# A change to a kernel

A Trainium2 kernel in Tile for eight cores. Each change is traced through the code before it is run; then its result is given, and at the end why.

## The inputs

From the reference program:

~~~python
kernel_name = 'mk_xattn_ffn_d2_seqx_r4_0787e5'
~~~

The reference program's inputs, by name, type and shape, before any split over the cores:

~~~text
x: bfloat16 [2, 1024, 256]
ctx_1024: bfloat16 [2, 77, 256]
L0_xattn_Wq: bfloat16 [256, 16, 64]
L0_xattn_Wk: bfloat16 [256, 16, 64]
L0_xattn_Wv: bfloat16 [256, 16, 64]
L0_xattn_scale_q: bfloat16 [64]
L0_xattn_scale_k: bfloat16 [64]
L0_xattn_Wo: bfloat16 [16, 64, 256]
L0_xattn_bo: bfloat16 [256]
L0_ffn_router_w: bfloat16 [256, 8]
L0_ffn_w_in: bfloat16 [8, 256, 256]
L0_ffn_b_in: bfloat16 [8, 256]
L0_ffn_w_out: bfloat16 [8, 256, 256]
L0_ffn_b_out: bfloat16 [8, 256]
L1_xattn_W: bfloat16 [256, 512]
L1_xattn_b: bfloat16 [256]
L1_ffn_router_w: bfloat16 [8, 256]
L1_ffn_router_b: bfloat16 [8]
L1_ffn_w1: bfloat16 [8, 1024, 256]
L1_ffn_b1: bfloat16 [8, 1024]
L1_ffn_w2: bfloat16 [8, 256, 1024]
L1_ffn_b2: bfloat16 [8, 256]
~~~

## The kernel

This version passes the check below.

~~~python
import concourse.bass as bass
import concourse.tile as tile
from concourse import mybir
BF = mybir.dt.bfloat16
F32 = mybir.dt.float32
ALU = mybir.AluOpType
ACT = mybir.ActivationFunctionType
AX = mybir.AxisListType
P = 128
NT = 2
TOK = 256
D = 256
NH = 16
DH = 64
NK = 77
E = 8
EPS_LN = 1e-5
EPS_RMS = 1e-6
GROUPS = [list(range(8))]
def input_shard_spec():
    all8 = ("core_a", "core_b", "hbm")
    return {
        "x": ("core_a", ("core_b", "hbm"), None),
        "ctx_1024": ("core_a", None, None),
        "L1_ffn_w1": (all8, None, None),
        "L1_ffn_w2": (all8, None, None),
    }
class Need:
    def __init__(self, *keys, on="pe", behind=None, slack=0.0, hold=0.0, guard=None, **res):
        self.keys, self.res, self.on = keys, res, on
        self.behind, self.slack, self.hold, self.guard = behind, slack, hold, guard
class Cost:
    def __init__(self, pe=0.0, act=0.0, dve=0.0, pool=0.0, lat=0.0, key=None, rel=None):
        self.pe, self.act, self.dve, self.pool, self.lat = pe, act, dve, pool, lat
        self.key, self.rel = key, rel or {}
class Sched:
    def __init__(self, res):
        self.streams, self.done = [], {}
        self.res = {k: [0.0] * n for k, n in res.items()}
        self.clk = dict(pe=0.0, act=0.0, dve=0.0, pool=0.0)
    def add(self, prio, gen, ready=0.0):
        self.streams.append([prio, len(self.streams), ready, gen, next(gen)])
    def ready(self, s):
        t = s[2]
        if s[4].guard and not s[4].guard():
            return None
        for k in s[4].keys:
            if k not in self.done:
                return None
            t = max(t, self.done[k])
        if s[4].behind:
            t = max(t, self.clk[s[4].behind] - s[4].slack)
        for r, n in s[4].res.items():
            free = sorted(self.res[r])
            if len(free) < n:
                return None
            t = max(t, free[n - 1])
        return t
    def run(self):
        while self.streams:
            cand = []
            for s in self.streams:
                r = self.ready(s)
                if r is not None:
                    cand.append([max(r, self.clk[s[4].on]), s[0], s[1], s])
            if not cand:
                assert all(s[4].guard for s in self.streams), [
                    (s[3].__name__, s[4].keys, s[4].res) for s in self.streams if not s[4].guard
                ]
                return
            for c in cand:
                if c[3][4].hold and c[1] >= 28:
                    for d in cand:
                        if d[1] < 20 and c[0] < d[0] < c[0] + c[3][4].hold:
                            c[0] = d[0] + 0.01
            now, _, _, s = min(cand, key=lambda c: c[:3])
            for r, n in s[4].res.items():
                self.res[r] = sorted(self.res[r])[n:]
            if s[4].on == "pe" and now > self.clk["pe"] + 0.4:
                self.awake(now - self.clk["pe"] - 0.3)
                self.clk["pe"] = now - 0.3
            c = next(s[3])
            t = now
            if c.pe:
                t = self.clk["pe"] = now + c.pe
                t += 0.1
            for e in ("act", "dve", "pool"):
                w = getattr(c, e)
                if w:
                    t = self.clk[e] = max(t, self.clk[e]) + w
                    t += 0.06
            t += c.lat
            for r, n in c.rel.items():
                self.res[r] += [t] * n
            if c.key is not None:
                self.done[c.key] = t
            s[2] = t
            try:
                s[4] = next(s[3])
            except StopIteration:
                self.streams.remove(s)
def kernel(tc, ins, outs):
    nc = tc.nc
    from contextlib import ExitStack
    with ExitStack() as ctx:
        const = ctx.enter_context(tc.tile_pool(name="const", bufs=1))
        work = ctx.enter_context(tc.tile_pool(name="work", bufs=2))
        small = ctx.enter_context(tc.tile_pool(name="small", bufs=4))
        hpool = ctx.enter_context(tc.tile_pool(name="hpool", bufs=4))
        psum = ctx.enter_context(
            tc.tile_pool(name="psum", bufs=7, space=bass.MemoryType.PSUM)
        )
        idle = ctx.enter_context(
            tc.tile_pool(name="idle", bufs=1, space=bass.MemoryType.PSUM)
        )
        def ps(shape, dt=F32):
            return psum.tile(shape, dt, tag="ps", name="ps")
        nc.scalar.preload_act_table_set("abs_reciprocal_sqrt_and_small")
        wake = const.tile([P, 2 * P], BF, name="wake")
        nc.vector.memset(wake[:], 0.0)
        ident = const.tile([P, P], BF, name="ident")
        nc.gpsimd.memset(ident[:], 1.0)
        nc.gpsimd.affine_select(
            out=ident[:], in_=ident[:], compare_op=ALU.is_equal, fill=0.0, base=0,
            pattern=[[-1, P]], channel_multiplier=1,
        )
        negh = const.tile([P, 1], F32, name="negh")
        nc.vector.memset(negh[:], -0.5)
        epsr = const.tile([P, 1], F32, name="epsr")
        nc.vector.memset(epsr[:], EPS_RMS)
        ones64 = const.tile([P, P], BF, name="ones64")
        nc.vector.memset(ones64[:], 0.0)
        nc.vector.memset(ones64[0:64, 0:64], 1.0)
        nc.vector.memset(ones64[64:128, 64:128], 1.0)
        inv128 = const.tile([P, P], BF, name="inv128")
        nc.vector.memset(inv128[:], 1.0 / 128)
        onesc = const.tile([P, 1], BF, name="onesc")
        nc.vector.memset(onesc[:], 1.0)
        kTb = const.tile([P, 8, 2, NK], BF, name="kTb")
        nc.vector.memset(kTb[:], 0.0)
        v1 = const.tile([NK, NH, DH + 1], BF, name="v1")
        nc.vector.memset(v1[:, :, DH:DH + 1], 1.0)
        def load_w(name, eng, view, shape):
            t = const.tile(shape, BF, name=name)
            eng.dma_start(out=t[:], in_=view)
            return t
        def qkv_view(name):
            return ins[name][:, :, :].rearrange("(p k) h e -> p k (h e)", k=2)
        wi_v = ins["L0_ffn_w_in"][:, :, :].rearrange("e (p k) h -> p e k h", k=2)
        wo_v = ins["L0_ffn_w_out"][:, :, :].rearrange("e (p m) d -> p e m d", m=2)
        xs = load_w("xs", nc.sync, ins["x"][0, :, :].rearrange("(t p) d -> p t d", p=P), [P, NT, D])
        cs = load_w("cs", nc.scalar, ins["ctx_1024"][0, :, :], [NK, D])
        sqk = const.tile([64, 2], BF, name="sqk")
        for i, nm in enumerate(("L0_xattn_scale_q", "L0_xattn_scale_k")):
            nc.scalar.dma_start(out=sqk[:, i:i + 1], in_=ins[nm][:].unsqueeze(1))
        wk = load_w("wk", nc.sync, qkv_view("L0_xattn_Wk"), [P, 2, 1024])
        wq = load_w("wq", nc.sync, qkv_view("L0_xattn_Wq"), [P, 2, 1024])
        wv = load_w("wv", nc.sync, qkv_view("L0_xattn_Wv"), [P, 2, 1024])
        w1n = load_w(
            "w1n", nc.sync,
            ins["L1_ffn_w1"][0, :, :].rearrange("(p j) d -> p j d", j=8), [P, 8, D],
        )
        w2n = load_w(
            "w2n", nc.sync,
            ins["L1_ffn_w2"][0, :, :].rearrange("(q p) h -> p q h", p=P), [P, 2, 1024],
        )
        wo = load_w(
            "wo", nc.sync,
            ins["L0_xattn_Wo"][:, :, :].rearrange("h e d -> (h e) d").rearrange("(c p) d -> p c d", p=P),
            [P, 8, D],
        )
        lw = load_w(
            "lw", nc.sync, ins["L1_xattn_W"][:, :].rearrange("(q p) d -> p q d", p=P), [P, 2, 512]
        )
        win, wout = [], []
        for q in range(2):
            win.append(load_w(f"win{q}", nc.sync, wi_v[:, 4 * q:4 * q + 4], [P, 4, 2, D]))
            wout.append(load_w(f"wout{q}", nc.sync, wo_v[:, 4 * q:4 * q + 4], [P, 4, 2, D]))
        sel = const.tile([P, 8, NK], BF, name="sel")
        xnT = const.tile([P, 2, TOK], BF, name="xnT")
        cT = const.tile([P, 2, NK], BF, name="cT")
        qnT = const.tile([P, 8, TOK], BF, name="qnT")
        mts = [[const.tile([P, P], BF, name=f"mt{t}{h}") for h in range(2)] for t in range(NT)]
        for t in range(NT):
            for h in range(2):
                nc.gpsimd.memset(mts[t][h][:], 0.0)
        mT = [const.tile([P, TOK], BF, name=f"mT{h}") for h in range(2)]
        PT = const.tile([NK, 8, 2, TOK], BF, name="PT")
        x1 = const.tile([P, NT, D], F32, name="x1")
        x1T = [const.tile([P, 2, P], BF, name=f"x1T{t}") for t in range(NT)]
        x2 = const.tile([P, NT, D], F32, name="x2")
        x2b = const.tile([P, NT, D], F32, name="x2b")
        x3 = const.tile([P, NT, D], F32, name="x3")
        x3T = const.tile([P, 2, TOK], BF, name="x3T")
        x4 = const.tile([P, NT, D], F32, name="x4")
        yb = [const.tile([P, D], BF, name=f"yb{t}") for t in range(NT)]
        binT = const.tile([P, 2, E], F32, name="binT")
        b1T = const.tile([P, 8, E], F32, name="b1T")
        rw1 = const.tile([P, 2, E], BF, name="rw1")
        lwT = const.tile([P, 4, D], BF, name="lwT")
        mb = const.tile([P, 2, P], BF, name="mb")
        sc = const.tile([P, 1], F32, name="sc")
        sc2 = const.tile([P, 2], F32, name="sc2")
        twice = const.tile([64, 2, 64], BF, name="twice")
        nc.vector.tensor_copy(out=twice[:], in_=ident[0:64, 0:64].unsqueeze(1).to_broadcast([64, 2, 64]))
        wsrc = [const.tile([P, 8, P], BF, name=f"wsrc{i}") for i in range(4)]
        wall = [const.tile([P, 8, 1024], BF, name=f"wall{i}") for i in range(4)]
        S = Sched(dict(ps=7, rms=3, h0=16, h1=6, h2=3))
        wps = idle.tile([P, 2 * P], F32, name="wps")
        def awake(us):
            for _ in range(int(us / 0.22)):
                nc.tensor.matmul(wps[:], lhsT=wake[:, 0:P], rhs=wake[:], start=True, stop=True)
        S.awake = awake
        for k, t in dict(
            x=2.3, ctx=2.5, wk=4.3, wq=5.9, sqk=5.9, wv=7.5, w1n=9.1, w2n=10.7, wo=12.6,
            lw=13.4, win0=17.0, win1=20.0, p0=26.0, p1=32.0, p2=38.0, p3=44.0,
        ).items():
            S.done[k] = t
        def layernorm(xin, keep=None):
            yield Need(on="dve", hold=0.35)
            st = small.tile([P, 6], F32, name="st")
            nc.vector.bn_stats(out=st[:], in_=xin)
            if keep is not None:
                nc.scalar.copy(out=keep, in_=xin)
            mv = small.tile([P, 2], F32, name="mv")
            nc.vector.bn_aggr(out=mv[:], in_=st[:])
            ve = small.tile([P, 1], F32, name="ve")
            nc.vector.tensor_scalar_add(out=ve[:], in0=mv[:, 1:2], scalar1=EPS_LN)
            rs = small.tile([P, 1], F32, name="rs")
            nc.gpsimd.tensor_tensor(out=rs[:], in0=ve[:], in1=negh[:], op=ALU.pow)
            yield Cost(dve=0.75, pool=0.6, lat=0.1)
            yield Need(on="dve", hold=0.35)
            xn = work.tile([P, D], BF, name="xn", bufs=3)
            nc.vector.tensor_scalar(
                out=xn[:], in0=xin, scalar1=mv[:, 0:1], scalar2=rs[:],
                op0=ALU.subtract, op1=ALU.mult,
            )
            yield Cost(dve=0.3)
            return xn
        def transpose_x(xn, dst, strided, key, rel=0):
            yield Need(ps=1)
            pt = ps([P, 2, P], BF)
            for k in range(2):
                src = xn[:].rearrange("p (a k) -> p k a", k=2)[:, k] if strided else xn[:, k * P:(k + 1) * P]
                nc.tensor.transpose(pt[:, k, :], src, ident[:])
            nc.vector.tensor_copy(out=dst, in_=pt[:])
            yield Cost(pe=0.12, dve=0.2, rel=dict(ps=1 + rel), key=key)
        small_in = {}
        def s_load():
            yield Need("xnT0", "xnT1", on="pool")
            bob = load_w("bob", nc.gpsimd, ins["L0_xattn_bo"][:].partition_broadcast(P), [P, D])
            rw0 = load_w(
                "rw0", nc.gpsimd,
                ins["L0_ffn_router_w"][:, :].rearrange("(p k) e -> p k e", k=2), [P, 2, E],
            )
            binr = load_w("binr", nc.gpsimd, ins["L0_ffn_b_in"][:, :], [E, D])
            bout = load_w("bout", nc.gpsimd, ins["L0_ffn_b_out"][:, :], [E, D])
            rw1r = load_w("rw1r", nc.gpsimd, ins["L1_ffn_router_w"][:, :], [E, D])
            b1r = load_w("b1r", nc.gpsimd, ins["L1_ffn_b1"][:, :], [E, 1024])
            b2r = load_w("b2r", nc.gpsimd, ins["L1_ffn_b2"][:, :], [E, D])
            lbb = load_w("lbb", nc.gpsimd, ins["L1_xattn_b"][:].partition_broadcast(P), [P, D])
            rb1 = load_w("rb1", nc.gpsimd, ins["L1_ffn_router_b"][:].partition_broadcast(P), [P, E])
            small_in.update(bob=bob, rw0=rw0, binr=binr, bout=bout, rw1r=rw1r, b1r=b1r, b2r=b2r, lbb=lbb, rb1=rb1)
            yield Cost(pool=9.0, lat=4.5, key="smalls")
        def s_x(t):
            yield Need("x", on="dve")
            yield Cost()
            xn = yield from layernorm(xs[:, t, :])
            yield from transpose_x(xn, xnT[:, :, t * P:(t + 1) * P], True, f"xnT{t}")
        def s_c():
            yield Need("ctx", ps=1)
            pt = ps([P, 2, 80], BF)
            for k in range(2):
                nc.tensor.transpose(
                    pt[:, k, 0:NK], cs[:].rearrange("n (a k) -> n k a", k=2)[:, k], ident[0:NK, 0:NK]
                )
            nc.vector.tensor_copy(out=cT[:], in_=pt[:, :, 0:NK])
            yield Cost(pe=0.12, dve=0.15, rel=dict(ps=1), key="cT")
            yield Need("smalls", ps=1)
            mp = ps([P, 2])
            for k in range(2):
                nc.tensor.matmul(
                    mp[:, k:k + 1], lhsT=cs[:, k * P:(k + 1) * P], rhs=onesc[0:NK, :], start=True, stop=True
                )
            nc.vector.tensor_scalar(
                out=mb[:], in0=mp[:].unsqueeze(2).to_broadcast([P, 2, P]), scalar1=1.0 / NK, scalar2=None,
                op0=ALU.mult,
            )
            yield Cost(pe=0.1, dve=0.4, rel=dict(ps=1), key="mb")
        def s_sel():
            yield Need("xnT0", "xnT1", on="dve")
            nc.vector.tensor_scalar(
                out=sel[:], in0=ident[:, 0:8].unsqueeze(2).to_broadcast([P, 8, NK]),
                scalar1=-1.0, scalar2=None, op0=ALU.mult,
            )
            yield Cost(dve=0.39, key="sel")
        def s_sc():
            yield Need("sqk", ps=1)
            pt = ps([P, 2])
            nc.tensor.matmul(pt[:], lhsT=twice[:].rearrange("p a e -> p (a e)"), rhs=sqk[:], start=True, stop=True)
            nc.vector.tensor_scalar(
                out=sc2[:], in0=pt[:], scalar1=0.3535533905932738, scalar2=None, op0=ALU.mult
            )
            nc.vector.tensor_tensor(out=sc[:], in0=sc2[:, 0:1], in1=sc2[:, 1:2], op=ALU.mult)
            yield Cost(pe=0.05, dve=0.3, rel=dict(ps=1), key="sc")
        def inv_rms(src, shape):
            n = shape[1] * shape[2]
            sq = work.tile(shape, BF, name="sq", bufs=3)
            nc.scalar.activation(out=sq[:], in_=src, func=ACT.Square)
            return sq
        def inv_rms2(sq, shape):
            sp = ps(shape)
            nc.tensor.matmul(sp[:], lhsT=ones64[:], rhs=sq[:], start=True, stop=True)
            rr = work.tile(shape, F32, name="rr", bufs=3)
            nc.scalar.activation(
                out=rr[:], in_=sp[:], func=ACT.Abs_reciprocal_sqrt, scale=1.0 / DH, bias=epsr[:]
            )
            return rr
        def s_q(t, g):
            tok = slice(t * P, (t + 1) * P)
            yield Need(f"xnT{t}", "wq", ps=2, rms=1)
            qp = ps([P, 4, P])
            for i in range(4):
                c = 4 * g + i
                for k in range(2):
                    nc.tensor.matmul(
                        qp[:, i, :], lhsT=wq[:, k, c * P:(c + 1) * P], rhs=xnT[:, k, tok],
                        start=(k == 0), stop=(k == 1),
                    )
            sq = inv_rms(qp[:], [P, 4, P])
            yield Cost(pe=0.5, act=0.5)
            yield Need()
            rr = inv_rms2(sq, [P, 4, P])
            nc.vector.tensor_tensor(out=qnT[:, 4 * g:4 * g + 4, tok], in0=qp[:], in1=rr[:], op=ALU.mult)
            if (t, g) == (1, 1):
                dummy = small.tile([1, 1], F32, name="dummy")
                nc.scalar.activation(out=dummy[:], in_=rr[0:1, 0, 0:1], func=ACT.Exp, scale=0.0)
                S.done["roots"] = 0.0
            yield Cost(pe=0.26, act=0.57 if (t, g) != (1, 1) else 1.9, dve=0.6, rel=dict(ps=2, rms=1), key=f"q{t}{g}")
        def s_k(b):
            yield Need("cT", "wk", ps=2, rms=1)
            kp = ps([P, 4, NK])
            for i in range(4):
                c = 4 * b + i
                for k in range(2):
                    nc.tensor.matmul(
                        kp[:, i, :], lhsT=wk[:, k, c * P:(c + 1) * P], rhs=cT[:, k, :],
                        start=(k == 0), stop=(k == 1),
                    )
            sq = inv_rms(kp[:], [P, 4, NK])
            yield Cost(pe=0.35, act=0.4)
            yield Need()
            rr = inv_rms2(sq, [P, 4, NK])
            yield Cost(pe=0.13, act=0.4)
            yield Need("sc", on="dve")
            for hh in range(2):
                pr = slice(hh * 64, hh * 64 + 64)
                nc.vector.scalar_tensor_tensor(
                    out=kTb[pr, 4 * b:4 * b + 4, hh, :], in0=kp[pr], scalar=sc[pr], in1=rr[pr],
                    op0=ALU.mult, op1=ALU.mult,
                )
            yield Cost(dve=0.9, rel=dict(ps=2, rms=1), key=f"k{b}")
        def s_v(b):
            yield Need("cT", "wv", "mT01", ps=1)
            vp = ps([NK, 512])
            for k in range(2):
                nc.tensor.matmul(
                    vp[:], lhsT=cT[:, k, :], rhs=wv[:, k, b * 512:(b + 1) * 512],
                    start=(k == 0), stop=(k == 1),
                )
            nc.vector.tensor_copy(
                out=v1[:, 8 * b:8 * b + 8, 0:DH], in_=vp[:].rearrange("n (h e) -> n h e", e=DH)
            )
            yield Cost(pe=0.53, dve=0.6, rel=dict(ps=1), key=f"v{b}")
        def s_max(t, b):
            yield Need(f"q{t}{b // 2}", f"k{b // 2}", hold=0.4, ps=1)
            sp = ps([P, 2, 2, NK])
            for i in range(2):
                c = 2 * b + i
                nc.tensor.matmul(
                    sp[:, i], lhsT=qnT[:, c, t * P:(t + 1) * P], rhs=kTb[:, c], start=True, stop=True,
                )
            nc.vector.reduce_max(
                out=mts[t][b // 2][:, 4 * (b % 2):4 * (b % 2) + 4],
                in_=sp[:].rearrange("p i j n -> p (i j) n"), axis=AX.X,
            )
            yield Cost(pe=0.16, dve=0.39, rel=dict(ps=1), key=f"m{t}{b}")
        def s_mT(t, h):
            yield Need(f"m{t}{2 * h}", f"m{t}{2 * h + 1}", ps=1)
            pt = ps([P, P], BF)
            nc.tensor.transpose(pt[:], mts[t][h][:], ident[:])
            nc.vector.tensor_copy(out=mT[h][:, t * P:(t + 1) * P], in_=pt[:])
            yield Cost(pe=0.07, dve=0.15, rel=dict(ps=1), key=f"mT{t}{h}")
        exps = []
        def s_p(t, b):
            h = b // 2
            tok = slice(t * P, (t + 1) * P)
            yield Need(f"mT{t}{h}", "sel", "roots", ps=1)
            sp = ps([NK, 2, 2, P])
            for i in range(2):
                c = 2 * b + i
                for j in range(2):
                    nc.tensor.matmul(
                        sp[:, i, j, :], lhsT=kTb[:, c, j, :], rhs=qnT[:, c, tok], start=True, stop=False
                    )
                    nc.tensor.matmul(
                        sp[:, i, j, :], lhsT=sel[:, 2 * (c % 4) + j, :], rhs=mT[h][:, tok],
                        start=False, stop=True,
                    )
            nc.scalar.activation(out=PT[:, 2 * b:2 * b + 2, :, tok], in_=sp[:], func=ACT.Exp)
            exps.append((t, b))
            if len(exps) == 8:
                dummy = small.tile([1, 1], F32, name="dummy")
                nc.scalar.activation(
                    out=dummy[:], in_=PT[0:1, 2 * b, 0, t * P:t * P + 1], func=ACT.Gelu_apprx_tanh
                )
                S.done["exps"] = 0.0
            yield Cost(pe=0.53, act=0.5 if len(exps) < 8 else 2.0, rel=dict(ps=1), key=f"P{t}{b}")
        ap_, heads = {}, [0, 0]
        def s_av(t, g):
            hl = range(4 * g, 4 * g + 4)
            yield Need(f"P{t}{g}", f"v{g // 2}", hold=0.5, ps=1)
            op = ps([P, 4, DH + 1])
            for i, h in enumerate(hl):
                nc.tensor.matmul(
                    op[:, i, :], lhsT=PT[:, h // 2, h % 2, t * P:(t + 1) * P], rhs=v1[:, h, :],
                    start=True, stop=True,
                )
            rz = small.tile([P, 4], F32, name="rz")
            nc.vector.reciprocal(out=rz[:], in_=op[:, :, DH])
            yield Cost(pe=0.15, dve=0.1, lat=0.1)
            yield Need(on="dve")
            on = work.tile([P, 4, DH], BF, name="on", bufs=6)
            nc.vector.tensor_tensor(
                out=on[:], in0=op[:, :, 0:DH], in1=rz[:].unsqueeze(2).to_broadcast([P, 4, DH]), op=ALU.mult
            )
            yield Cost(dve=0.34, lat=0.1, rel=dict(ps=1))
            yield Need(hold=0.25, ps=1)
            pt = ps([P, 2, P], BF)
            onf = on[:].rearrange("p h e -> p (h e)")
            for c in range(2):
                nc.tensor.transpose(pt[:, c, :], onf[:, c * P:(c + 1) * P], ident[:])
            oT = work.tile([P, 2, P], BF, name="oT", bufs=6)
            nc.vector.tensor_copy(out=oT[:], in_=pt[:])
            yield Cost(pe=0.14, dve=0.2, lat=0.1, rel=dict(ps=1))
            yield Need(f"ap{t}", "wo")
            heads[t] += 1
            for c in range(2):
                nc.tensor.matmul(
                    ap_[t][:], lhsT=oT[:, c, :], rhs=wo[:, 2 * g + c, :], start=False,
                    stop=(heads[t] == 4 and c == 1),
                )
            yield Cost(pe=0.27, key=f"o{t}{g}")
        def s_o(t):
            yield Need("smalls", f"P{t}0", *(["o03"] if t else []), ps=1)
            ap_[t] = ps([P, D])
            nc.tensor.matmul(ap_[t][:], lhsT=ident[:], rhs=xs[:, t, :], start=True, stop=False)
            nc.tensor.matmul(ap_[t][:], lhsT=inv128[:], rhs=small_in["bob"][:], start=False, stop=False)
            yield Cost(pe=0.27, lat=-0.1, key=f"ap{t}")
            yield Need(*[f"o{t}{g}" for g in range(4)], on="dve")
            yield Cost()
            xn = yield from layernorm(ap_[t][:], x1[:, t, :])
            yield from transpose_x(xn, x1T[t][:], True, f"x1T{t}", rel=1)
        def s_route(t, xkey, xT, rw, rbias, name, brow, addto):
            yield Need(xkey, "smalls", "bT", "exps", ps=1)
            rw, brow = small_in.get(rw, rw1), small_in[brow]
            rbias = small_in.get(rbias)
            lp = ps([P, E])
            for k in range(2):
                nc.tensor.matmul(lp[:], lhsT=xT[:, k, :], rhs=rw[:, k, :], start=(k == 0), stop=(k == 1 and rbias is None))
            if rbias is not None:
                nc.tensor.matmul(lp[:], lhsT=inv128[:], rhs=rbias[:], start=False, stop=True)
            mx = small.tile([P, 8], F32, name="mx")
            nc.vector.max(out=mx[:], in_=lp[:])
            yield Cost(pe=0.06, dve=0.08, lat=0.12)
            yield Need(on="dve")
            df = small.tile([P, E], F32, name="df")
            nc.vector.tensor_scalar(out=df[:], in0=lp[:], scalar1=mx[:, 0:1], scalar2=None, op0=ALU.subtract)
            top = small.tile([P, E], F32, name="top")
            nc.vector.tensor_scalar(out=top[:], in0=lp[:], scalar1=mx[:, 1:2], scalar2=None, op0=ALU.is_ge)
            th = small.tile([P, E], F32, name="th")
            nc.scalar.activation(out=th[:], in_=df[:], func=ACT.Tanh, scale=0.5)
            yield Cost(dve=0.28, lat=0.3, rel=dict(ps=1))
            yield Need(on="dve")
            dn = small.tile([P, E], F32, name="dn")
            nc.vector.tensor_scalar(out=dn[:], in0=th[:], scalar1=-1.0, scalar2=1.0, op0=ALU.mult, op1=ALU.add)
            yield Cost(dve=0.08, lat=0.1)
            yield Need(on="dve")
            rd = small.tile([P, E], F32, name="rd")
            nc.vector.reciprocal(out=rd[:], in_=dn[:])
            yield Cost(dve=0.12, lat=0.1)
            yield Need(on="dve")
            pe = small.tile([P, E], F32, name="pe")
            nc.vector.scalar_tensor_tensor(
                out=pe[:], in0=th[:], scalar=1.0, in1=rd[:], op0=ALU.add, op1=ALU.mult
            )
            yield Cost(dve=0.08, lat=0.1)
            def total():
                sm = small.tile([P, 1], F32, name="sm")
                nc.vector.reduce_sum(out=sm[:], in_=pe[:], axis=AX.X)
                yield Cost(dve=0.08, lat=0.1)
                yield Need(on="dve")
                rs = small.tile([P, 1], F32, name="rsm")
                nc.vector.reciprocal(out=rs[:], in_=sm[:])
                return rs
            gate = small.tile([P, E], F32, name="gate")
            gb = small.tile([P, E], BF, name="gb")
            if addto is None:
                yield Need(on="dve")
                nc.vector.tensor_tensor(out=gate[:], in0=pe[:], in1=top[:], op=ALU.mult)
                gates[name] = gate
                yield Cost(dve=0.1, lat=0.1, key=name)
                yield Need(on="dve")
                nc.vector.tensor_copy(out=gb[:], in_=gate[:])
                yield Cost(dve=0.08)
                yield Need(on="dve")
                rsum[t] = yield from total()
                yield Cost(dve=0.08, lat=0.1, key=f"rs{t}")
            else:
                yield Need(on="dve")
                rs = yield from total()
                yield Cost(dve=0.08, lat=0.1)
                yield Need(on="dve")
                nc.vector.scalar_tensor_tensor(
                    out=gate[:], in0=pe[:], scalar=rs[:], in1=top[:], op0=ALU.mult, op1=ALU.mult
                )
                gates[name] = gate
                yield Cost(dve=0.14, lat=0.1, key=name)
                yield Need(on="dve")
                nc.vector.tensor_copy(out=gb[:], in_=gate[:])
                yield Cost(dve=0.08, lat=0.1)
            yield Need(ps=1)
            pt = ps([E, P], BF)
            nc.tensor.transpose(pt[:], gb[:], ident[:])
            gT = small.tile([E, P], BF, name="gT")
            nc.vector.tensor_copy(out=gT[:], in_=pt[:])
            yield Cost(pe=0.06, dve=0.15, rel=dict(ps=1))
            yield Need(ps=1)
            bp = ps([P, D])
            if addto is None:
                nc.tensor.matmul(bp[:], lhsT=gT[:], rhs=brow[:], start=True, stop=False)
                sums[t] = bp
                yield Cost(pe=0.25, key=f"b0{t}")
            else:
                nc.tensor.matmul(bp[:], lhsT=gT[:], rhs=brow[:], start=True, stop=True)
                key = addto(t, bp[:], None)
                yield Cost(pe=0.25, dve=0.4, rel=dict(ps=1), key=key)
        sums, rsum = {}, {}
        gates = {}
        count = {}
        def adder(name, base, acc, total, out):
            def add(t, src, scalar):
                n = count[name, t] = count.get((name, t), 0) + 1
                a = acc[n % 2][:, t, :]
                if n == 2:
                    if scalar is None:
                        nc.vector.tensor_copy(out=a, in_=src)
                    else:
                        nc.vector.tensor_scalar(out=a, in0=src, scalar1=scalar, scalar2=None, op0=ALU.mult)
                else:
                    in1 = (base if n == 1 else acc[n % 2])[:, t, :]
                    if scalar is None:
                        nc.vector.tensor_tensor(out=a, in0=src, in1=in1, op=ALU.add)
                    else:
                        nc.vector.scalar_tensor_tensor(
                            out=a, in0=src, scalar=scalar, in1=in1, op0=ALU.mult, op1=ALU.add
                        )
                if n < total:
                    return None
                nc.vector.tensor_tensor(out=out(t), in0=acc[0][:, t, :], in1=acc[1][:, t, :], op=ALU.add)
                return f"{name}{t}"
            return add
        add1 = adder("y", x3, [x2b, x4], 17, lambda t: yb[t][:])
        def s_f0(t, e):
            yield Need(f"x1T{t}", "bT", "exps", f"win{e // 4}", behind="act", slack=1.0, ps=1, h0=1)
            wi = win[e // 4][:, e % 4]
            hp = ps([P, 2, P])
            for m in range(2):
                for k in range(2):
                    nc.tensor.matmul(
                        hp[:, m, :], lhsT=wi[:, k].rearrange("p (a m) -> p m a", m=2)[:, m],
                        rhs=x1T[t][:, k, :], start=(k == 0), stop=(k == 1),
                    )
            hT = hpool.tile([P, 2, P], BF, name="hT0", bufs=16)
            for m in range(2):
                nc.scalar.activation(
                    out=hT[:, m, :], in_=hp[:, m, :], func=ACT.Gelu_apprx_tanh, bias=binT[:, m, e:e + 1]
                )
            yield Cost(pe=0.22, act=0.51, rel=dict(ps=1))
            by_dve = t == 0 and e % 2 == 0
            yield Need(f"g0{t}", behind="dve" if by_dve else "act", slack=1.0, ps=1)
            yp = ps([P, D])
            for m in range(2):
                nc.tensor.matmul(
                    yp[:], lhsT=hT[:, m, :], rhs=wout[e // 4][:, e % 4, m, :],
                    start=(m == 0), stop=(m == 1),
                )
            ys = work.tile([P, D], BF, name="ys", bufs=4)
            gate = gates[f"g0{t}"][:, e:e + 1]
            if by_dve:
                nc.vector.tensor_scalar(out=ys[:], in0=yp[:], scalar1=gate, scalar2=None, op0=ALU.mult)
                yield Cost(pe=0.27, dve=0.4, lat=0.1, rel=dict(ps=1, h0=1))
            else:
                nc.scalar.activation(out=ys[:], in_=yp[:], func=ACT.Copy, scale=gate)
                yield Cost(pe=0.27, act=0.36, lat=0.1, rel=dict(ps=1, h0=1))
            yield Need(f"b0{t}")
            done0[t] += 1
            nc.tensor.matmul(sums[t][:], lhsT=ident[:], rhs=ys[:], start=False, stop=done0[t] == E)
            yield Cost(pe=0.14, key=f"f{t}{e}")
        done0 = [0, 0]
        def s_join(t):
            yield Need(f"rs{t}", *[f"f{t}{e}" for e in range(E)], on="dve")
            nc.vector.scalar_tensor_tensor(
                out=x2[:, t, :], in0=sums[t][:], scalar=rsum[t][:], in1=x1[:, t, :], op0=ALU.mult, op1=ALU.add
            )
            yield Cost(dve=0.4, lat=0.1, rel=dict(ps=1), key=f"x2{t}")
        def s_l1(t):
            yield Need("lwT", "mb", f"x2{t}", ps=2)
            lp = ps([P, D])
            for k in range(2):
                nc.tensor.matmul(lp[:], lhsT=mb[:, k, :], rhs=lwT[:, 2 + k, :], start=(k == 0), stop=False)
            nc.tensor.matmul(lp[:], lhsT=inv128[:], rhs=small_in["lbb"][:], start=False, stop=False)
            yield Cost(pe=0.33, lat=-0.4)
            xn = yield from layernorm(x2[:, t, :])
            x2T = work.tile([P, 2, P], BF, name="x2T")
            yield Need()
            pt = ps([P, 2, P], BF)
            for k in range(2):
                nc.tensor.transpose(pt[:, k, :], xn[:, k * P:(k + 1) * P], ident[:])
            nc.vector.tensor_copy(out=x2T[:], in_=pt[:])
            yield Cost(pe=0.12, dve=0.2, rel=dict(ps=1))
            yield Need()
            for k in range(2):
                nc.tensor.matmul(lp[:], lhsT=x2T[:, k, :], rhs=lwT[:, k, :], start=False, stop=(k == 1))
            nc.vector.tensor_tensor(out=x3[:, t, :], in0=lp[:], in1=x2[:, t, :], op=ALU.add)
            yield Cost(pe=0.22, dve=0.4, rel=dict(ps=1))
            xn = yield from layernorm(x3[:, t, :])
            yield from transpose_x(xn, x3T[:, :, t * P:(t + 1) * P], False, f"x3T{t}")
        started = {(half, e): set() for half in range(2) for e in range(E)}
        def s_f1(half, e, ts):
            n = len(ts) * P
            tag = f"h{len(ts)}"
            tok = slice(ts[0] * P, ts[0] * P + n)
            per = 512 // n
            w1v = wall[2 * half][:, e].rearrange("p (k i h) -> p k i h", k=2, i=4)
            w2v_ = wall[2 * half + 1][:, e].rearrange("p (i d) -> p i d", i=4)
            taken = started[half, e]
            yield Need(
                *[f"x3T{t}" for t in ts], f"p{2 * half}", "bT", guard=lambda: not taken.intersection(ts), behind="act", slack=0.6, ps=4 // per, **{tag: 1},
            )
            taken.update(ts)
            hT = hpool.tile([P, 4, n], BF, name="hT1", tag=tag, bufs=6 if n == P else 3)
            for g in range(4 // per):
                hp = ps([P, per, n])
                for i in range(per):
                    j = g * per + i
                    for k in range(2):
                        nc.tensor.matmul(
                            hp[:, i, :], lhsT=w1v[:, k, j, :], rhs=x3T[:, k, tok],
                            start=(k == 0), stop=(k == 1),
                        )
                for i in range(per):
                    j = g * per + i
                    nc.scalar.activation(
                        out=hT[:, j, :], in_=hp[:, i, :], func=ACT.Gelu_apprx_tanh,
                        bias=b1T[:, 4 * half + j, e:e + 1],
                    )
            yield Cost(
                pe=8 * 0.0004167 * n, act=4 * (0.358 if n == 256 else 0.251),
                lat=-0.4 if n == 256 else 0, rel=dict(ps=4 // per),
            )
            for ti, t in enumerate(ts):
                yield Need(f"g1{t}", f"p{2 * half + 1}", behind="dve", slack=0.7, ps=1)
                yp = ps([P, D])
                for j in range(4):
                    nc.tensor.matmul(
                        yp[:], lhsT=hT[:, j, ti * P:(ti + 1) * P], rhs=w2v_[:, j, :],
                        start=(j == 0), stop=(j == 3),
                    )
                key = add1(t, yp[:], gates[f"g1{t}"][:, e:e + 1])
                rel = dict(ps=1)
                lat = -0.56
                if ti == len(ts) - 1:
                    rel[tag] = 1
                    lat = 0
                yield Cost(pe=0.43, dve=0.4, lat=lat, rel=rel, key=key)
        def s_w1(half):
            yield Need("w1n", "exps" if half else "k1", behind="act", slack=0.1, ps=1)
            pt = ps([P, 2, 4, P], BF)
            for k in range(2):
                for i in range(4):
                    nc.tensor.transpose(pt[:, k, i, :], w1n[:, 4 * half + i, k * P:(k + 1) * P], ident[:])
            nc.scalar.copy(out=wsrc[2 * half][:], in_=pt[:].rearrange("p k i h -> p (k i) h"))
            yield Cost(pe=0.53, act=0.92, rel=dict(ps=1), key=f"ws{2 * half}")
        def s_w2(half):
            w2v = w2n[:].rearrange("p q (a j) -> p q j a", j=8)
            yield Need("w2n", "exps" if half else "k1", behind="act", slack=0.1, ps=1)
            pt = ps([P, 4, 2, P], BF)
            for i in range(4):
                for q in range(2):
                    nc.tensor.transpose(pt[:, i, q, :], w2v[:, q, 4 * half + i], ident[:])
            nc.scalar.copy(out=wsrc[2 * half + 1][:], in_=pt[:].rearrange("p i q h -> p (i q) h"))
            yield Cost(pe=0.53, act=0.92, rel=dict(ps=1), key=f"ws{2 * half + 1}")
        def s_bc():
            yield Need("ws0", on="pool")
            with tc.collective(
                replica_groups=GROUPS, shared_outs=[w[:] for w in wall], sems=4
            ) as cc:
                yield Cost()
                incs = []
                for i in range(4):
                    yield Need(f"ws{i}", on="pool")
                    incs.append(cc.remote_dma_broadcast_einops(
                        wall[i][:], wsrc[i][:].rearrange("p a b -> p (a b)"),
                        remote_sem=cc.sems[i], repeat="R p f -> S p R f",
                    ))
                    yield Cost()
                yield Need(on="pool")
                for i in range(4):
                    cc.wait_inc(cc.sems[i], incs[i], acquire=[wall[i][:]])
            yield Cost(key="sent")
        ov = outs[0][:, :, :].rearrange("b s d -> (b s) d").rearrange("(r t p) d -> t p r d", t=NT, p=P)
        def s_out():
            yield Need("g10", "g11", "sent", on="pool")
            ev = [const.tile([P, 8, D], BF, name=f"ev{t}", tag=("wq", "wk")[t]) for t in range(NT)]
            with tc.collective(
                replica_groups=GROUPS, shared_outs=[e_[:] for e_ in ev], sems=2
            ) as cc:
                yield Cost()
                for t in range(NT):
                    yield Need(f"y{t}", on="pool")
                    inc = cc.remote_dma_broadcast_einops(
                        ev[t][:], yb[t][:], remote_sem=cc.sems[t], repeat="R p f -> S p R f"
                    )
                    cc.wait_inc(cc.sems[t], inc, acquire=[ev[t][:]])
                    nc.sync.dma_start(out=ov[t], in_=ev[t][:])
                    yield Cost()
        def s_small():
            yield Need("smalls", ps=1)
            pt = ps([P, 12, E], BF)
            for m in range(2):
                nc.tensor.transpose(
                    pt[:, m, :], small_in["binr"][:].rearrange("e (a m) -> e m a", m=2)[:, m], ident[0:E, 0:E]
                )
            for j in range(8):
                nc.tensor.transpose(
                    pt[:, 2 + j, :], small_in["b1r"][:].rearrange("e (a j) -> e j a", j=8)[:, j], ident[0:E, 0:E]
                )
            for k in range(2):
                nc.tensor.transpose(pt[:, 10 + k, :], small_in["rw1r"][:, k * P:(k + 1) * P], ident[0:E, 0:E])
            nc.vector.tensor_copy(out=binT[:], in_=pt[:, 0:2])
            nc.vector.tensor_copy(out=b1T[:], in_=pt[:, 2:10])
            nc.vector.tensor_copy(out=rw1[:], in_=pt[:, 10:12])
            yield Cost(pe=0.4, dve=0.4, rel=dict(ps=1), key="bT")
        def s_lw():
            yield Need("lw", "exps", "o03", behind="act", ps=1)
            pt = ps([P, 4, 2, P], BF)
            for kk in range(4):
                for q in range(2):
                    nc.tensor.transpose(pt[:, kk, q, :], lw[:, q, kk * P:(kk + 1) * P], ident[:])
            nc.scalar.copy(out=lwT[:], in_=pt[:].rearrange("p a q e -> p a (q e)"))
            yield Cost(pe=0.53, act=0.92, rel=dict(ps=1), key="lwT")
        for t in range(NT):
            S.add(0, s_x(t))
        S.add(1, s_c())
        S.add(1, s_sc())
        S.add(1, s_sel())
        S.add(0.5, s_load())
        for b in range(2):
            S.add(2, s_k(b))
        for t in range(NT):
            p = 30 * t
            for g in range(2):
                S.add(3 + 0.1 * g + 5 * t, s_q(t, g))
                S.add(2.5 + p, s_mT(t, g))
            for b in range(4):
                S.add(4 + b * 0.1 + p, s_max(t, b))
                S.add(5 + b * 0.1 + p, s_p(t, b))
            S.add(5.95 + p, s_o(t))
            for g in range(4):
                S.add(6 + p + 0.1 * g, s_av(t, g))
            S.add(10 + p, s_route(t, f"x1T{t}", x1T[t], "rw0", None, f"g0{t}", "bout", None))
            for e in range(E):
                S.add(20 + p + e, s_f0(t, e))
            S.add(11 + p, s_join(t))
            S.add(12 + p, s_l1(t))
            S.add(14 + p, s_route(t, f"x3T{t}", x3T[:, :, t * P:(t + 1) * P], "rw1", "rb1", f"g1{t}", "b2r", add1))
        for b in range(2):
            S.add(4.95, s_v(b))
        for half in range(2):
            S.add(28, s_w1(half))
            S.add(28, s_w2(half))
        S.add(2.2, s_bc())
        S.add(40, s_out())
        S.add(28, s_small())
        S.add(15, s_lw())
        for half in range(2):
            for e in range(E):
                i = half * E + e
                S.add(70 + i, s_f1(half, e, [0, 1]))
                S.add(90 + i, s_f1(half, e, [0]))
                S.add(110 + i, s_f1(half, e, [1]))
        ET = mybir.EngineType
        with tc.manual_schedule(engines={ET.PE, ET.Activation, ET.DVE, ET.Pool}):
            S.run(); import sys; print("DONE", {k: round(v + 8.7, 2) for k, v in S.done.items()}, S.clk, file=sys.stderr)
~~~

## The check

Each version is built for the chip and then run in the instruction-level simulator with its race detector on. The run must end, and the outputs must be finite and agree with the reference within bounds. A version can fail by a data race, a semaphore race, a deadlock, NaN or inf, wrong values, a read of memory that it has not written, or a refusal by the build. The simulator fills memory that was never written with NaN and refuses most reads of bytes that still belong to an earlier tile. Tile gives a tile its slot at its first write; tiles of one tag take their slots in the order in which the code first writes them, while other ready work may be reordered; a deadlock over slots is found when the kernel is built.

## Change 1, to the kernel above

~~~diff
--- before.py
+++ after.py
@@ -194,7 +194,6 @@
         x3T = const.tile([P, 2, TOK], BF, name="x3T")
         x4 = const.tile([P, NT, D], F32, name="x4")
         yb = [const.tile([P, D], BF, name=f"yb{t}") for t in range(NT)]
-        binT = const.tile([P, 2, E], F32, name="binT")
         b1T = const.tile([P, 8, E], F32, name="b1T")
         rw1 = const.tile([P, 2, E], BF, name="rw1")
         lwT = const.tile([P, 4, D], BF, name="lwT")
@@ -205,7 +204,7 @@
         nc.vector.tensor_copy(out=twice[:], in_=ident[0:64, 0:64].unsqueeze(1).to_broadcast([64, 2, 64]))
         wsrc = [const.tile([P, 8, P], BF, name=f"wsrc{i}") for i in range(4)]
         wall = [const.tile([P, 8, 1024], BF, name=f"wall{i}") for i in range(4)]
-        S = Sched(dict(ps=7, rms=3, h0=16, h1=6, h2=3))
+        S = Sched(dict(ps=7, rms=3, h0=16, ys=10, h1=6, h2=3))
         wps = idle.tile([P, 2 * P], F32, name="wps")
         def awake(us):
             for _ in range(int(us / 0.22)):
@@ -246,6 +245,8 @@
             nc.vector.tensor_copy(out=dst, in_=pt[:])
             yield Cost(pe=0.12, dve=0.2, rel=dict(ps=1 + rel), key=key)
         small_in = {}
+        binr = const.tile([P, D], BF, name="binr")
+        nc.vector.memset(binr[:], 0.0)
         def s_load():
             yield Need("xnT0", "xnT1", on="pool")
             bob = load_w("bob", nc.gpsimd, ins["L0_xattn_bo"][:].partition_broadcast(P), [P, D])
@@ -253,14 +254,14 @@
                 "rw0", nc.gpsimd,
                 ins["L0_ffn_router_w"][:, :].rearrange("(p k) e -> p k e", k=2), [P, 2, E],
             )
-            binr = load_w("binr", nc.gpsimd, ins["L0_ffn_b_in"][:, :], [E, D])
+            nc.gpsimd.dma_start(out=binr[0:E, :], in_=ins["L0_ffn_b_in"][:, :])
             bout = load_w("bout", nc.gpsimd, ins["L0_ffn_b_out"][:, :], [E, D])
             rw1r = load_w("rw1r", nc.gpsimd, ins["L1_ffn_router_w"][:, :], [E, D])
             b1r = load_w("b1r", nc.gpsimd, ins["L1_ffn_b1"][:, :], [E, 1024])
             b2r = load_w("b2r", nc.gpsimd, ins["L1_ffn_b2"][:, :], [E, D])
             lbb = load_w("lbb", nc.gpsimd, ins["L1_xattn_b"][:].partition_broadcast(P), [P, D])
             rb1 = load_w("rb1", nc.gpsimd, ins["L1_ffn_router_b"][:].partition_broadcast(P), [P, E])
-            small_in.update(bob=bob, rw0=rw0, binr=binr, bout=bout, rw1r=rw1r, b1r=b1r, b2r=b2r, lbb=lbb, rb1=rb1)
+            small_in.update(bob=bob, rw0=rw0, bout=bout, rw1r=rw1r, b1r=b1r, b2r=b2r, lbb=lbb, rb1=rb1)
             yield Cost(pool=9.0, lat=4.5, key="smalls")
         def s_x(t):
             yield Need("x", on="dve")
@@ -535,13 +536,13 @@
             gT = small.tile([E, P], BF, name="gT")
             nc.vector.tensor_copy(out=gT[:], in_=pt[:])
             yield Cost(pe=0.06, dve=0.15, rel=dict(ps=1))
-            yield Need(ps=1)
-            bp = ps([P, D])
             if addto is None:
-                nc.tensor.matmul(bp[:], lhsT=gT[:], rhs=brow[:], start=True, stop=False)
-                sums[t] = bp
+                yield Need(f"s0{t}")
+                add0(t, gT[:], brow[:])
                 yield Cost(pe=0.25, key=f"b0{t}")
             else:
+                yield Need(ps=1)
+                bp = ps([P, D])
                 nc.tensor.matmul(bp[:], lhsT=gT[:], rhs=brow[:], start=True, stop=True)
                 key = addto(t, bp[:], None)
                 yield Cost(pe=0.25, dve=0.4, rel=dict(ps=1), key=key)
@@ -576,26 +577,27 @@
             wi = win[e // 4][:, e % 4]
             hp = ps([P, 2, P])
             for m in range(2):
+                nc.tensor.matmul(
+                    hp[:, m, :], lhsT=binr[:].rearrange("e (a m) -> e m a", m=2)[:, m],
+                    rhs=ident[:, e:e + 1].to_broadcast([P, P]), start=True, stop=False,
+                )
                 for k in range(2):
                     nc.tensor.matmul(
                         hp[:, m, :], lhsT=wi[:, k].rearrange("p (a m) -> p m a", m=2)[:, m],
-                        rhs=x1T[t][:, k, :], start=(k == 0), stop=(k == 1),
+                        rhs=x1T[t][:, k, :], start=False, stop=(k == 1),
                     )
             hT = hpool.tile([P, 2, P], BF, name="hT0", bufs=16)
-            for m in range(2):
-                nc.scalar.activation(
-                    out=hT[:, m, :], in_=hp[:, m, :], func=ACT.Gelu_apprx_tanh, bias=binT[:, m, e:e + 1]
-                )
-            yield Cost(pe=0.22, act=0.51, rel=dict(ps=1))
-            by_dve = t == 0 and e % 2 == 0
-            yield Need(f"g0{t}", behind="dve" if by_dve else "act", slack=1.0, ps=1)
+            nc.scalar.activation(out=hT[:], in_=hp[:], func=ACT.Gelu_apprx_tanh)
+            yield Cost(pe=0.4, act=0.36, rel=dict(ps=1))
+            by_dve = t == 0 or e % 2 == 0
+            yield Need(f"g0{t}", behind="dve" if by_dve else "act", slack=0.4 if by_dve else 0.8, ps=1, ys=1)
             yp = ps([P, D])
             for m in range(2):
                 nc.tensor.matmul(
                     yp[:], lhsT=hT[:, m, :], rhs=wout[e // 4][:, e % 4, m, :],
                     start=(m == 0), stop=(m == 1),
                 )
-            ys = work.tile([P, D], BF, name="ys", bufs=4)
+            ys = work.tile([P, D], BF, name="ys", bufs=10)
             gate = gates[f"g0{t}"][:, e:e + 1]
             if by_dve:
                 nc.vector.tensor_scalar(out=ys[:], in0=yp[:], scalar1=gate, scalar2=None, op0=ALU.mult)
@@ -603,33 +605,44 @@
             else:
                 nc.scalar.activation(out=ys[:], in_=yp[:], func=ACT.Copy, scale=gate)
                 yield Cost(pe=0.27, act=0.36, lat=0.1, rel=dict(ps=1, h0=1))
-            yield Need(f"b0{t}")
+            yield Need(f"s0{t}")
+            add0(t, ident[:], ys[:])
+            yield Cost(pe=0.14, key=f"f{t}{e}", rel=dict(ys=1))
+        def s_sum(t):
+            yield Need(f"x1T{t}", ps=1)
+            sums[t] = ps([P, D])
+            yield Cost(key=f"s0{t}")
+        def add0(t, lhsT, rhs):
             done0[t] += 1
-            nc.tensor.matmul(sums[t][:], lhsT=ident[:], rhs=ys[:], start=False, stop=done0[t] == E)
-            yield Cost(pe=0.14, key=f"f{t}{e}")
+            nc.tensor.matmul(sums[t][:], lhsT=lhsT, rhs=rhs, start=done0[t] == 1, stop=done0[t] == E + 1)
         done0 = [0, 0]
         def s_join(t):
-            yield Need(f"rs{t}", *[f"f{t}{e}" for e in range(E)], on="dve")
+            yield Need(f"rs{t}", f"b0{t}", *[f"f{t}{e}" for e in range(E)], on="dve")
             nc.vector.scalar_tensor_tensor(
                 out=x2[:, t, :], in0=sums[t][:], scalar=rsum[t][:], in1=x1[:, t, :], op0=ALU.mult, op1=ALU.add
             )
             yield Cost(dve=0.4, lat=0.1, rel=dict(ps=1), key=f"x2{t}")
-        def s_l1(t):
-            yield Need("lwT", "mb", f"x2{t}", ps=2)
-            lp = ps([P, D])
+        lps = {}
+        def s_l1a(t):
+            yield Need("lwT", "mb", f"g0{t}", ps=1)
+            lp = lps[t] = ps([P, D])
             for k in range(2):
                 nc.tensor.matmul(lp[:], lhsT=mb[:, k, :], rhs=lwT[:, 2 + k, :], start=(k == 0), stop=False)
             nc.tensor.matmul(lp[:], lhsT=inv128[:], rhs=small_in["lbb"][:], start=False, stop=False)
-            yield Cost(pe=0.33, lat=-0.4)
+            yield Cost(pe=0.4, key=f"lp{t}")
+        def s_l1(t):
+            yield Need(f"x2{t}", on="dve")
+            yield Cost()
             xn = yield from layernorm(x2[:, t, :])
             x2T = work.tile([P, 2, P], BF, name="x2T")
-            yield Need()
+            yield Need(ps=1)
             pt = ps([P, 2, P], BF)
             for k in range(2):
                 nc.tensor.transpose(pt[:, k, :], xn[:, k * P:(k + 1) * P], ident[:])
             nc.vector.tensor_copy(out=x2T[:], in_=pt[:])
             yield Cost(pe=0.12, dve=0.2, rel=dict(ps=1))
-            yield Need()
+            yield Need(f"lp{t}")
+            lp = lps[t]
             for k in range(2):
                 nc.tensor.matmul(lp[:], lhsT=x2T[:, k, :], rhs=lwT[:, k, :], start=False, stop=(k == 1))
             nc.vector.tensor_tensor(out=x3[:, t, :], in0=lp[:], in1=x2[:, t, :], op=ALU.add)
@@ -685,7 +698,7 @@
                     lat = 0
                 yield Cost(pe=0.43, dve=0.4, lat=lat, rel=rel, key=key)
         def s_w1(half):
-            yield Need("w1n", "exps" if half else "k1", behind="act", slack=0.1, ps=1)
+            yield Need("w1n", "k1", behind="act", slack=0.1, ps=1)
             pt = ps([P, 2, 4, P], BF)
             for k in range(2):
                 for i in range(4):
@@ -694,7 +707,7 @@
             yield Cost(pe=0.53, act=0.92, rel=dict(ps=1), key=f"ws{2 * half}")
         def s_w2(half):
             w2v = w2n[:].rearrange("p q (a j) -> p q j a", j=8)
-            yield Need("w2n", "exps" if half else "k1", behind="act", slack=0.1, ps=1)
+            yield Need("w2n", "k1", behind="act", slack=0.1, ps=1)
             pt = ps([P, 4, 2, P], BF)
             for i in range(4):
                 for q in range(2):
@@ -738,22 +751,17 @@
         def s_small():
             yield Need("smalls", ps=1)
             pt = ps([P, 12, E], BF)
-            for m in range(2):
-                nc.tensor.transpose(
-                    pt[:, m, :], small_in["binr"][:].rearrange("e (a m) -> e m a", m=2)[:, m], ident[0:E, 0:E]
-                )
             for j in range(8):
                 nc.tensor.transpose(
                     pt[:, 2 + j, :], small_in["b1r"][:].rearrange("e (a j) -> e j a", j=8)[:, j], ident[0:E, 0:E]
                 )
             for k in range(2):
                 nc.tensor.transpose(pt[:, 10 + k, :], small_in["rw1r"][:, k * P:(k + 1) * P], ident[0:E, 0:E])
-            nc.vector.tensor_copy(out=binT[:], in_=pt[:, 0:2])
             nc.vector.tensor_copy(out=b1T[:], in_=pt[:, 2:10])
             nc.vector.tensor_copy(out=rw1[:], in_=pt[:, 10:12])
             yield Cost(pe=0.4, dve=0.4, rel=dict(ps=1), key="bT")
         def s_lw():
-            yield Need("lw", "exps", "o03", behind="act", ps=1)
+            yield Need("lw", "k1", behind="act", slack=0.1, ps=1)
             pt = ps([P, 4, 2, P], BF)
             for kk in range(4):
                 for q in range(2):
@@ -772,10 +780,10 @@
             p = 30 * t
             for g in range(2):
                 S.add(3 + 0.1 * g + 5 * t, s_q(t, g))
-                S.add(2.5 + p, s_mT(t, g))
+                S.add(2.5 + 14 * t, s_mT(t, g))
             for b in range(4):
-                S.add(4 + b * 0.1 + p, s_max(t, b))
-                S.add(5 + b * 0.1 + p, s_p(t, b))
+                S.add(4 + b * 0.1 + 14 * t, s_max(t, b))
+                S.add(5 + b * 0.1 + 14 * t, s_p(t, b))
             S.add(5.95 + p, s_o(t))
             for g in range(4):
                 S.add(6 + p + 0.1 * g, s_av(t, g))
@@ -783,7 +791,9 @@
             for e in range(E):
                 S.add(20 + p + e, s_f0(t, e))
             S.add(11 + p, s_join(t))
+            S.add(11 + p, s_sum(t))
             S.add(12 + p, s_l1(t))
+            S.add(27.5 + p, s_l1a(t))
             S.add(14 + p, s_route(t, f"x3T{t}", x3T[:, :, t * P:(t + 1) * P], "rw1", "rb1", f"g1{t}", "b2r", add1))
         for b in range(2):
             S.add(4.95, s_v(b))
@@ -793,7 +803,7 @@
         S.add(2.2, s_bc())
         S.add(40, s_out())
         S.add(28, s_small())
-        S.add(15, s_lw())
+        S.add(27, s_lw())
         for half in range(2):
             for e in range(E):
                 i = half * E + e
~~~

### Trace

**Step 1. Hunks.**
- `binT` (64 B per partition) goes.
- `Sched` gains `ys=10`.
- `binr` becomes a `[P, D]` tile, memset to 0 on VectorE. The DMA then writes rows `0:E`, and `small_in` loses that name.
- `s_route`: the layer-0 branch takes no PSUM tile and calls `add0` after `s0{t}`. The other branch keeps `Need(ps=1)`.
- `s_f0`: a bias matmul opens each `hp` group, one Gelu covers both halves, `by_dve` widens, and `ys` has 10 buffers under resource `ys`.
- `s_sum` and `add0` are new. `s_join` also needs `b0{t}`.
- `s_l1` splits into `s_l1a` (bias part, `lps`) and `s_l1`.
- `s_w1`, `s_w2` and `s_lw` need `k1` instead of `exps`.
- `s_small` drops the `binr` transposes.
- Priorities of t=1 `s_mT`, `s_max` and `s_p` drop from +30 to +14. `s_sum` and `s_l1a` are added, and `s_lw` moves to 27.

**Step 2. Is the bias matmul right?** `lhsT=binr[:].rearrange("e (a m) -> e m a", m=2)[:, m]` is [128, 128]. `rhs=ident[:, e:e + 1].to_broadcast([P, P])` has K=128, N=128, with step 0 on the free dim. The output is sum over p of `binr[p, 2a+m] * ident[p, e]`, which is `binr[e, 2a+m]` for every token. `w_in` uses the same split, `"p (a m) -> p m a"`, so the row order agrees. Both operands are bf16 in SBUF starting at partition 0, and the free step is an ordinary element step. For e=0, 3 and 7 the selecting row is 0, 3 and 7, all inside the DMA-written rows.

**Step 3. Who writes binr?** Rows 8..127 must be finite, since 0 times NaN is NaN. `nc.vector.memset(binr[:], 0.0)` covers all 128 partitions before `S.run()`. The DMA in `s_load` overlaps rows 0..7, and Tile orders that WAW. `s_f0` needs `bT`, and `s_small` needs `smalls`, so the DMA is traced before any matmul reads `binr`. The name is now a kernel-level closure, and no second tile named `binr` remains.

**Step 4. Flags in `hp`.** For m=0 the order is bias `start=True`, k=0 `start=False`, k=1 `stop`. Then m=1 begins with `start=True`. The Trainium skill's PSUM page says this clears the bits of the whole bank but not the data. Group m=0 is already finished, so nothing adds to it afterwards. `hp` is 1 KiB, one bank. The Gelu reads [128, 256] after all six matmuls.

**Step 5. Flags in `sums`.** `add0` increments `done0[t]`. The first call has `start` true (1 == 1), a middle call at 5 has neither flag, and the ninth has `stop` (9 == E + 1). There are eight `f0` calls and one from the router. PE runs matmuls in program order, so whichever is traced first carries the start. The router's call has K=8 and the same [128, 256] output. `s_join` needs all eight `f` keys and now `b0{t}`, so its read is traced after the ninth.

**Step 6. Does a tile() without a write hurt?** `s_sum` calls `ps([P, D])` and writes nothing. Tile gives the slot at first write, so the scheduler reserves early, which is conservative. In program order, live tiles stay at or below the 7 counted.

**Step 7. Balance of `ps`.** `s_sum` takes 1 and `s_join` returns 1. `s_l1a` takes 1, and the last `lp` read returns 1. The `s_l1` transpose takes and returns 1. The layer-1 router branch takes and returns 1. In `s_f0`, `hp` and `yp` each take and return 1.

**Step 8. Can `S.run` run out of candidates?** The long holders are `sums0`, `lp0` and `ap1`, or later `sums0`, `sums1`, `lp0` and `lp1`. `ap1` is released when `x1T1` is given, so `sums1` follows it. Three slots remain at the worst. What the holders wait for (`s_f0`, `s_av`, `s_route`) needs one slot at a time, and `s_q` and `s_k` need two. Each `ys` holder waits only on `s0{t}`, which hangs on `x1T{t}` and one slot. No circle forms.

**Step 9. `ys` slots.** There are 16 tiles in 10 buffers, and a tile's resource returns after its `add0` is traced. The eleventh first write therefore comes after an earlier reader in program order. `hT0` has 16 buffers for 16 tiles.

**Step 10. Slots outside the resources: `oT` and `on`, 6 buffers for 8 uses.** Could earlier t=1 exps make a seventh `oT` before `o00` is traced? `o00` needs `ap0`, which needs `smalls`: about 5.2 + 9.0 + 4.5, near 18.8 on the model clock. Candidates are chosen by time first and priority second, so the new priorities only break ties, and `s_p(0, b)` still leads `s_p(1, b)`. The extra ScalarE copies (`s_w1(1)` from 9.1, `s_w2(1)` from 10.7, `s_lw` from 13.4, 0.92 each) now come before or among the exps and push `P1b` later by about 2.8. That moves the seventh `oT` away from the danger. The clocks here are estimates, so a small risk remains.

**Step 11. Moved weight preparation.** `wsrc[2]`, `wsrc[3]` and `lwT` have their own tiles, and their sources carry DMA dependencies. Each `pt` is 2048 B, one bank. Copy is in every activation set per the Trainium skill's ScalarE page. `cc.wait_inc` is traced earlier on Pool. What it waits for comes from `wsrc` copies traced before it, on every core alike, so no circle arises. `s_f1` still follows it, since `x3T` comes much later.

**Step 12. `s_l1a` inputs.** `mb` needs `smalls`, so `lbb` exists. `lwT` is a key it waits for. `s_l1` waits for `lp{t}` before `lps[t]`. The group starts in `s_l1a` and ends with `stop` in `s_l1`, alone in its bank.

**Step 13. `s_small`.** `pt[:, 0:2]` is now unwritten, and the copies read only `2:10` and `10:12`.

**Step 14. Space, 32-byte padding.** `const` without small inputs is 157632 B, and small inputs add 5184: 162816. `work` is xn 1536, sq 3072, rr 6144, on 3072, oT 3072, ys 5120, x2T 1024 = 23040. `hpool` is 8192 + 6144 + 6144 = 20480. `small` is 17 tags × 128 + 1024 = 3200. The total is 209536 against about 212,800, so it fits by about 3,300.

**Step 15. Weighing.** No certain fault was found. The riskiest new access is the full 128-row read of `binr`, closed by `nc.vector.memset(binr[:], 0.0)`. What stays open is the slot order of `oT` under the shifted schedule. The forecast is a pass.

Verdict before the run: it passes the check (chance of passing: 77 in 100).

### Result

The version passed the check.

## Why change 1 passed

A near version deadlocked:

~~~text
concourse.bass_interp.DeadlockException: Deadlock detected!
Tile ys_796 (needed by I-797, InstTensorScalarPtr from kernel.py::603) is waiting for a slot of tag 'ys' (without tag= or offset=, a tile's tag is its name) of pool 'work' (bufs=4); all of that tag's slots are held by ys_776, ys_781, ys_786, ys_791.
If the tiles on a line above must be live at the same time, raise bufs= for their tag or give some of them another tag.
Core 0, ins I-811, InstTensorScalarPtr from kernel.py::603 deadlocked waiting for instruction I-797, InstTensorScalarPtr from kernel.py::603 to start in instruction I-811
[cut]
~~~

From that version to this one (the hunks that bear on the fault; one other is left out):

~~~diff
--- before.py
+++ after.py
@@ -205,5 +205,5 @@
         wsrc = [const.tile([P, 8, P], BF, name=f"wsrc{i}") for i in range(4)]
         wall = [const.tile([P, 8, 1024], BF, name=f"wall{i}") for i in range(4)]
-        S = Sched(dict(ps=7, rms=3, h0=16, h1=6, h2=3))
+        S = Sched(dict(ps=7, rms=3, h0=16, ys=10, h1=6, h2=3))
         wps = idle.tile([P, 2 * P], F32, name="wps")
         def awake(us):
@@ -537,11 +537,11 @@
             nc.vector.tensor_copy(out=gT[:], in_=pt[:])
             yield Cost(pe=0.06, dve=0.15, rel=dict(ps=1))
-            yield Need(ps=1)
-            bp = ps([P, D])
             if addto is None:
-                nc.tensor.matmul(bp[:], lhsT=gT[:], rhs=brow[:], start=True, stop=False)
-                sums[t] = bp
+                yield Need(f"s0{t}")
+                add0(t, gT[:], brow[:])
                 yield Cost(pe=0.25, key=f"b0{t}")
             else:
+                yield Need(ps=1)
+                bp = ps([P, D])
                 nc.tensor.matmul(bp[:], lhsT=gT[:], rhs=brow[:], start=True, stop=True)
                 key = addto(t, bp[:], None)
@@ -591,5 +591,5 @@
             yield Cost(pe=0.4, act=0.36, rel=dict(ps=1))
             by_dve = t == 0 or e % 2 == 0
-            yield Need(f"g0{t}", behind="dve" if by_dve else "act", slack=1.0, ps=1)
+            yield Need(f"g0{t}", behind="dve" if by_dve else "act", slack=0.4 if by_dve else 0.8, ps=1, ys=1)
             yp = ps([P, D])
             for m in range(2):
@@ -598,5 +598,5 @@
                     start=(m == 0), stop=(m == 1),
                 )
-            ys = work.tile([P, D], BF, name="ys", bufs=4)
+            ys = work.tile([P, D], BF, name="ys", bufs=10)
             gate = gates[f"g0{t}"][:, e:e + 1]
             if by_dve:
@@ -606,11 +606,17 @@
                 nc.scalar.activation(out=ys[:], in_=yp[:], func=ACT.Copy, scale=gate)
                 yield Cost(pe=0.27, act=0.36, lat=0.1, rel=dict(ps=1, h0=1))
-            yield Need(f"b0{t}")
+            yield Need(f"s0{t}")
+            add0(t, ident[:], ys[:])
+            yield Cost(pe=0.14, key=f"f{t}{e}", rel=dict(ys=1))
+        def s_sum(t):
+            yield Need(f"x1T{t}", ps=1)
+            sums[t] = ps([P, D])
+            yield Cost(key=f"s0{t}")
+        def add0(t, lhsT, rhs):
             done0[t] += 1
-            nc.tensor.matmul(sums[t][:], lhsT=ident[:], rhs=ys[:], start=False, stop=done0[t] == E)
-            yield Cost(pe=0.14, key=f"f{t}{e}")
+            nc.tensor.matmul(sums[t][:], lhsT=lhsT, rhs=rhs, start=done0[t] == 1, stop=done0[t] == E + 1)
         done0 = [0, 0]
         def s_join(t):
-            yield Need(f"rs{t}", *[f"f{t}{e}" for e in range(E)], on="dve")
+            yield Need(f"rs{t}", f"b0{t}", *[f"f{t}{e}" for e in range(E)], on="dve")
             nc.vector.scalar_tensor_tensor(
                 out=x2[:, t, :], in0=sums[t][:], scalar=rsum[t][:], in1=x1[:, t, :], op0=ALU.mult, op1=ALU.add
@@ -786,4 +792,5 @@
                 S.add(20 + p + e, s_f0(t, e))
             S.add(11 + p, s_join(t))
+            S.add(11 + p, s_sum(t))
             S.add(12 + p, s_l1(t))
             S.add(27.5 + p, s_l1a(t))
~~~

The weakest place is `ys`: each tile holds its slot until the matmul that adds it into `sums[t]`. In the near version that matmul came after `yield Need(f"b0{t}")`, the tag had 4 buffers, and `Sched` counted none of them.

The message shows the result: `ys_776`, `ys_781`, `ys_786` and `ys_791` hold all four slots, I-797 waits for one, and I-811, from the same line, waits for I-797 to start. Key `b0{t}` needs the VectorE copies into `gb` and `gT`. Likely those stood behind I-797 in the manually fixed VectorE order, so the adds that would free a slot could never come; the printed part does not name that pair.

This version cuts the loop twice. The add waits only for `s0{t}`, which `s_sum` gives after `x1T{t}` and one PSUM slot, and `add0` sets `start=done0[t] == 1`, so whichever term is traced first opens the group. And `ys=1` is taken before `yp` and returned after the add, against `bufs=10`: an eleventh first write follows an earlier add in trace order. The check's text says that a tile takes its slot at its first write, and the message shows the next tile waiting while every slot of the tag is held.

The kernel before the change also had 4 buffers and the `b0{t}` wait; only its trace order, with half of t=0 on ScalarE, likely protected it.

On a chip. No chip run of this version is shown, and a pass in the simulator leaves that open.

The trace in hindsight. The forecast was right. Steps 5, 8 and 9 decided it: any term may open the group, each `ys` holder "waits only on `s0{t}`", and the 10-slot resource returns after `add0`.

Step 1 is false in "need `k1` instead of `exps`": half 0 of `s_w1` and `s_w2` already needed `k1`, and `s_lw` also lost `"o03"`. Step 10 is false in "the new priorities only break ties": the hold rule in `Sched.run` also compares priorities with 28 and 20. So t=1 `s_max`, moved from 34 to 18, is no longer held back, and streams at 28 or more that have a `hold` now give way to it. Its 18.8 stands, because `run` adds 0.06 after the pool cost, though 5.2 is an estimate. Step 11 is false in letting `cc.wait_inc` wait on Pool: by default the call only announces a count and holds no engine, and this core's later accesses to the `acquire` buffers, here the reads of `wall`, wait for it. The space sum recounts to 209536 B, about 3,300 under the limit.

The `oT` doubt of step 10 is settled for this build: no slot deadlock. No resource in the code guards its 6 buffers.

To carry over. When a hand-ordered schedule keeps tiles alive until a later key, check that a resource sized to the tag's buffers bounds them, and that the releasing key needs nothing queued behind the next tile's first write on the same engine.
